# A change to a kernel

A Trainium2 kernel in raw Bass. Each change is traced through the code before it is run; then its result is given, and at the end why.

## The inputs

The reference program's inputs, by name, type and shape:

~~~text
x: float32 [8, 256, 256]
ctx_1024: float32 [8, 120, 256]
mask_1x1xSxS2_ik0: int32 [1, 1, 256, 120]
L0_xattn_w_q: float32 [256, 256]
L0_xattn_w_k: float32 [256, 256]
L0_xattn_w_v: float32 [256, 256]
L0_xattn_w_o: float32 [256, 256]
L0_ffn_gate_w: float32 [256, 64]
L0_ffn_shared_gate_w: float32 [256, 1]
L0_ffn_shared_gate_up_w: float32 [256, 1024]
L0_ffn_shared_down_w: float32 [512, 256]
L0_ffn_expert_gate_up_w: float32 [64, 256, 256]
L0_ffn_expert_down_w: float32 [64, 128, 256]
L1_xattn_W_q: float32 [256, 256]
L1_xattn_b_q: float32 [256]
L1_xattn_W_k: float32 [256, 256]
L1_xattn_b_k: float32 [256]
L1_xattn_W_v: float32 [256, 256]
L1_xattn_b_v: float32 [256]
L1_xattn_W_o: float32 [256, 256]
L1_xattn_b_o: float32 [256]
L1_ffn_gate_weight: float32 [32, 256]
L1_ffn_gate_bias: float32 [32]
L1_ffn_w_gate: float32 [32, 256, 128]
L1_ffn_w_up: float32 [32, 256, 128]
L1_ffn_w_down: float32 [32, 128, 256]
L1_ffn_shared_w_gate: float32 [256, 128]
L1_ffn_shared_w_up: float32 [256, 128]
L1_ffn_shared_w_down: float32 [128, 256]
L1_ffn_anchor_w_gate: float32 [16, 256, 64]
L1_ffn_anchor_w_up: float32 [16, 256, 64]
L1_ffn_anchor_w_down: float32 [16, 64, 256]
~~~

## The kernel

This version passes the check below. Parts that the changes do not touch are left out, as marked.

~~~python
import numpy as np
import concourse.bass as bass
from concourse import mybir
from contextlib import ExitStack
F32 = mybir.dt.float32
I32 = mybir.dt.int32
U32 = mybir.dt.uint32
ALU = mybir.AluOpType
ACT = mybir.ActivationFunctionType
AX = mybir.AxisListType
P = 128
D = 256
NT = 16
NB = 8
SK = 120
H = 16
ROW = 280
E0 = 64
CAP = 128
R1 = 32
NA = 16
E1 = R1 + NA
T1 = 128
TA = 32
K0 = 8
K1 = 7
NEW = 24
BIG = 65536.0
SEG = 17
DUM = R1 * SEG
SEG_A = DUM + 1
DUM_A = SEG_A + NA * SEG
BIG1 = 131072.0
OFF = 30000.0
NEG = -3.0e38
EPS = 1e-5
MAGIC = float(0x5F3759DF)
def constants():
# ... lines 39 to 42 left out
    parts = [
# ... lines 44 to 50 left out
        ("step", np.broadcast_to(np.where(j == 0, -1, P * j)[:, :16], (P, 16))),
        ("nb1", np.broadcast_to(BIG1 - P * (SEG * j + (j >= R1))[:, :E1], (P, E1))),
        ("part", p),
        ("pad", np.full((P, 48), NEG)),
    ]
    at, place, cols = 0, {}, []
# ... lines 57 to 61 left out
class Queues:
    def __init__(self):
        self.lists = {e: [] for e in ("pe", "act", "dve", "pool", "sp")}
        self.count = {}
    def put(self, engine, sem, inc, fn, waits):
        q = self.lists[engine]
        for w in waits:
            for tok in (w if isinstance(w, list) else [w]):
                if tok is not None:
                    q.append(("wait", tok))
        self.count[sem] = self.count.get(sem, 0) + inc
        q.append(("do", fn, sem, inc))
        return (sem, self.count[sem])
    def pe(self, fn, *waits):
        return self.put("pe", "pe", 1, fn, waits)
    def act(self, fn, *waits):
        return self.put("act", "act", 1, fn, waits)
    def dve(self, fn, *waits):
        return self.put("dve", "dve", 1, fn, waits)
    def pool(self, fn, *waits):
        return self.put("pool", "pool", 1, fn, waits)
    def dma(self, sem, fn, *waits, engine="sp"):
        return self.put(engine, sem, 16, fn, waits)
    def wait(self, engine, *waits):
        for tok in waits:
            self.lists[engine].append(("wait", tok))
    def register(self, engine, fn, *waits):
        self.wait(engine, *waits)
        self.lists[engine].append(("register", fn))
    def run(self, engine, eng, sems):
        seen = {}
        for item in self.lists[engine]:
            if item[0] == "wait":
                sem, n = item[1]
# ... lines 96 to 100 left out
            elif item[0] == "set":
                eng.preload_act_table_set(item[1])
            else:
                _, fn, sem, inc = item
                fn(eng).then_inc(sems[sem], inc)
def build(nc, a, out):
    place = constants()[1]
    ncst = sum(n for _, n in place.values())
    buf0 = nc.dram_tensor("buf0", [E0 * P, ROW], F32)
    buf1 = nc.dram_tensor("buf1", [(DUM_A + 1) * P, ROW], F32)
    yb0 = nc.dram_tensor("yb0", [2048 * K0, D], F32)
    yb1 = nc.dram_tensor("yb1", [2048 * 6, D], F32)
    yba = nc.dram_tensor("yba", [2048, D], F32)
# ... lines 114 to 116 left out
    with ExitStack() as ctx:
        def sb(name, shape, dt=F32):
            return ctx.enter_context(nc.sbuf_tensor(name, shape, dt))
        PS = ctx.enter_context(nc.psum_tensor("PS", [P, 8, 512], F32))
        C = sb("C", [P, ncst])
        def cst(name):
            o, n = place[name]
            return C[:, o:o + n]
        ident, upper, ones = cst("ident"), cst("upper"), cst("ones")
        X = sb("X", [P, NT, D])
        H2T = sb("H2T", [P, 2, NT * P])
        HR = sb("HR", [P, 4, ROW])
        WS1 = sb("WS1", [P, 768])
        BX = sb("BX", [P, 4, ROW])
        XT = sb("XT", [P, 3, 2, P])
        SL = sb("SL", [P, 2, P])
        AC = sb("AC", [P, 3, P])
        AT = sb("AT", [P, 2, P])
        YT = sb("YT", [P, 3, D])
        DF = sb("DF", [P, 4])
        WC = sb("WC", [P, 8])
        DI = sb("DI", [P, T1 + TA], I32)
        TE = sb("TE", [P, T1 + TA])
        TI = sb("TI", [P, T1 + TA], I32)
        JK = sb("JK", [P, 2, 2, 8])
        SS_ = sb("SS_", [P, 2, 512])
        AS_ = sb("AS_", [P, 4, 512])
        BO = sb("BO", [1, D])
        BQK = sb("BQK", [P, 4])
        GB = sb("GB", [P, R1])
        WR1 = sb("WR1", [P, 2, R1])
        SIG = sb("SIG", [P, NT])
        ST = sb("ST", [P, 4, 2, 6])
        MV = sb("MV", [P, 4, 2, 2])
        NW = sb("NW", [P, 4, 2, 2])
        MX = sb("MX", [P, 3, 8])
        RC = sb("RC", [P, 2, H])
        T2_ = sb("T2_", [P, 4, 64])
        KEY = sb("KEY", [P, 4, 64])
        SUM = sb("SUM", [P, 2, 64])
        M8 = sb("M8", [P, 4, 8])
        G8 = sb("G8", [P, 4, 4, 8])
        GS = sb("GS", [P, 4, 16])
        R8 = sb("R8", [P, 4, 2, 8])
        IX = sb("IX", [P, 4, 8], U32)
# ... lines 162 to 164 left out
        RI = sb("RI", [P, 4, 8], I32)
        K8 = sb("K8", [P, 4, 8])
        Z = sb("Z", [P, ROW])
        TU = sb("TU", [P, T1 + TA], I32)
        PAD = sb("PAD", [P, E1], I32)
        TOT = sb("TOT", [P, E1])
        TIL = sb("TIL", [P, E1])
        CUM = sb("CUM", [P, E1])
        CNT = sb("CNT", [P, 8])
        CMP = sb("CMP", [P, E1])
        R = sb("R", [P, 32768])
        at = [0]
        def reg(n):
            at[0] += n
            return R[:, at[0] - n:at[0]]
        CT = reg(1920).rearrange("p (c n) -> p c n", c=2)
        VA = reg(NB * H * 17).rearrange("p (b h d) -> p b h d", b=NB, h=H)
        AW1 = reg(4 * 512).rearrange("p (w c n) -> p w c n", w=4, c=2)
        KT = reg(1920).rearrange("p (c n) -> p c n", c=2)
        KBD = reg(4 * 960).rearrange("p (s c n) -> p s c n", s=2, c=2)
        AW0 = reg(4 * 512).rearrange("p (w c n) -> p w c n", w=4, c=2)
        YL = reg(3 * 2048).rearrange("p (s n) -> p s n", s=3)
        lo = at[0]
        HH = reg(2 * 512).rearrange("p (s n d) -> p s n d", s=2, n=2)
        HT = reg(2 * 512).rearrange("p (s c t) -> p s c t", s=2, c=2)
        QT = reg(2 * 512).rearrange("p (s c t) -> p s c t", s=2, c=2)
        SM = reg(3 * 960).rearrange("p (s h k) -> p s h k", s=3, h=8)
        PT = reg(4 * 512).rearrange("p (s h t) -> p s h t", s=4, h=4)
        CX = reg(2 * 256).rearrange("p (s d) -> p s d", s=2)
        CXT = reg(2 * 256).rearrange("p (s c t) -> p s c t", s=2, c=2)
        CAPM = reg(2 * SK).rearrange("p (n k) -> p n k", n=2)
        MSK = reg(2 * SK).rearrange("p (n k) -> p n k", n=2).bitcast(I32)
        MF = reg(2 * SK).rearrange("p (n k) -> p n k", n=2)
        BV = reg(D)
        LG = reg(256).rearrange("p (s e) -> p s e", s=4)
        RP = reg(256).rearrange("p (s e) -> p s e", s=4)
        SEL = reg(256).rearrange("p (s e) -> p s e", s=4)
        EQ = reg(12 * R1).rearrange("p (s n) -> p s n", s=2)
# ... lines 203 to 205 left out
        EWR = R[:, lo - 13824:lo + 4608].rearrange("p (s n) -> p s n", s=NEW)
# ... lines 207 to 209 left out
        WA = R[:, 24576:28672].rearrange("p (l n) -> p l n", l=NA)
        WD = R[0:64, 28672:32768].rearrange("p (l n) -> p l n", l=NA)
        YF = R[:, 0:NT * 1536].rearrange("p (s n) -> p s n", s=NT)
        YA = R[:, 24576:24576 + NT * D].rearrange("p (s n) -> p s n", s=NT)
        def ld(sem, dst, src, *waits, engine="sp"):
            return q.dma(sem, lambda e: e.dma_start(dst, src), *waits, engine=engine)
        def chunks(name):
            return a[name].rearrange("(c p) n -> p c n", p=P)
# ... lines 218 to 220 left out
        def x_load(i):
            t_x[i] = ld(f"l_x{i}", X[:, 4 * i:4 * i + 4, :], x_d[:, 4 * i:4 * i + 4, :])
        names = ["wq0", "wk0", "wv0", "wo0", "wq1", "wk1", "wv1", "wo1"]
        def w_load(i):
            t_w[names[i]] = ld("l_" + names[i], (AW1 if i > 3 else AW0)[:, i % 4, :, :], chunks(names[i]))
        w_load(1)
        t_ct = ld("l_ct", CT, chunks("ctxT"))
# ... lines 228 to 248 left out
        t_bq = q.dve(lambda e: e.tensor_scalar(BQK[:, 0:2], BQK[:, 0:2], 0.25, None, ALU.mult), t_small)
        t_z = q.pool(lambda e: e.memset(Z[:, :], 0.0))
        t_kz = q.pool(lambda e: e.memset(KBD, 0.0))
        t_va1 = q.pool(lambda e: e.memset(VA[:, :, :, 16:17], 1.0))
# ... lines 253 to 258 left out
        def clear(kind, flat, r0, n):
            width = flat.shape[2]
            src = Z[:, 0:width].unsqueeze(1).broadcast_to([P, n, width])
            clr[kind].append(q.dma("z_" + kind, lambda e: e.dma_start(flat[:, r0:r0 + n, :], src), t_z, engine="act"))
        later = [("b0", b0f, r, 8) for r in range(0, 64, 8)] + [("y0", y0f, r, 8) for r in range(0, 128, 8)]
        def clear_some(n):
            for _ in range(n):
                if later:
                    clear(*later.pop(0))
        t_dum = [q.dma("z_dum", lambda e, u=u: e.dma_start(buf1[u * P:u * P + P, :], Z[:, :]), t_z, engine="act")
                 for u in (DUM, DUM_A)]
        t = q.dve(lambda e: e.tensor_scalar(MF, MSK, 0.0, None, ALU.is_equal), t_mask)
# ... lines 271 to 274 left out
        def got(key):
            return free.get(key)
        held = {5: False, 7: False}
        def misc():
            while True:
                for bank in (5, 7):
                    if not held[bank]:
                        held[bank] = True
                        return bank, PS[:, bank, 0:256]
                yield
        def give(bank, t):
            free[("M", bank)] = t
            held[bank] = False
        def got_bank(bank):
            return free.get(("M", bank))
# ... lines 290 to 309 left out
        def mm(e, out_, pairs):
            for i, (l, r) in enumerate(pairs):
                m = e.matmul(out_, l, r, start=(i == 0), stop=(i == len(pairs) - 1))
            return m
        def tr2(e, out_, src):
            e.transpose(out_[:, 0:128], src[:, 0:128], ident)
            return e.transpose(out_[:, 128:256], src[:, 128:256], ident)
        def attention(l, t_kz, x_ready, before, route, rows, behind_it):
            wq, wk, wv, wo = ((AW1 if l else AW0)[:, i, :, :] for i in range(4))
            tw = [t_w[names[4 * l + i]] for i in range(4)]
            kt_t = []
            for c in range(2):
                for half in range(2):
# ... lines 323 to 328 left out
                    if l == 0:
                        t = q.act(lambda e, bank=bank, dst=dst: e.copy(dst, PS[:, bank, 0:480]), t)
                    else:
                        t = q.act(lambda e, bank=bank, dst=dst, c=c: e.activation(
                            dst, PS[:, bank, 0:480], ACT.Identity, bias=BQK[:, 2 + c:3 + c]), t, t_small)
# ... lines 334 to 337 left out
            def prepare(b):
                s = b % 2
                while l and 2 * b + 1 not in xc_t:
                    yield
                h_t[b] = []
                yield from layernorm([2 * b, 2 * b + 1], s, lambda i: HH[:, s, i, :],
                                     [x_ready(2 * b), x_ready(2 * b + 1), got(("HH", s, 0)), got(("HH", s, 1))],
                                     h_t[b])
                while b > 1 and (4 * b - 5, 1) not in s_t:
                    yield
                for h in range(8):
                    kb_t[b] = q.dma(f"kb{s}", lambda e, h=h: e.dma_start(
                        KBD[16 * h:16 * h + 16, s, :, h * SK:h * SK + SK],
                        KT[16 * h:16 * h + 16, :, b * SK:b * SK + SK]), kt_t, t_kz, got(("KBD", s)))
# ... lines 352 to 366 left out
                for c in range(2):
# ... lines 368 to 373 left out
                    if l == 0:
                        t = q.act(lambda e, c=c, m=m: e.activation(
                            QT[:, s, c, :], m, ACT.Copy, scale=0.25), t, got(("QT", s)))
                    else:
                        t = q.act(lambda e, c=c, m=m: e.activation(
                            QT[:, s, c, :], m, ACT.Identity, bias=BQK[:, c:c + 1], scale=0.25),
# ... lines 380 to 389 left out
                if l == 0:
                    t = q.dve(lambda e: e.tensor_copy(dst, src), t, t_va1)
                else:
                    t = q.dve(lambda e: e.tensor_tensor(
                        dst, src, BV[0:SK, :].rearrange("p (h d) -> p h d", h=H), ALU.add), t, t_small, got("VA"))
# ... lines 395 to 397 left out
            def scores(u, half):
                n, c = u // 2, u % 2
                b, s = n // 2, (n // 2) % 2
                while b not in qt_t:
                    step()
                w = (2 * u + half) % 3
                s_t[u, half] = q.pe(lambda e: e.matmul(
                    psum_scores(u, half),
                    QT[:, s, c, (n % 2) * P:(n % 2) * P + P],
                    KBD[:, s, c, half * 480:half * 480 + 480].rearrange("p (h k) -> p h k", h=4),
                    start=True, stop=True), qt_t[b], kb_t[b], got(("S", w)))
                free[("QT", s)] = free[("KBD", s)] = s_t[u, half]
            def psum_scores(u, half):
                return PS[:, (2 * u + half) % 3, :].rearrange("p (h k) -> p h k", k=P)[:, :, 0:SK]
            def cap(u, half):
                n, z = u // 2, u % 3
                s_t[u, half] = q.dve(lambda e: e.scalar_tensor_tensor(
                    out=SM[:, z, 4 * half:4 * half + 4, :], in0=psum_scores(u, half), scalar=-1.0e9,
                    in1=CAPM[:, n % 2, :].unsqueeze(1).broadcast_to([P, 4, SK]),
                    op0=ALU.max, op1=ALU.min), s_t[u, half], t_cap, got(("SM", z)))
                free[("S", (2 * u + half) % 3)] = s_t[u, half]
            def highest(u, half):
                z, hs = u % 3, slice(4 * half, 4 * half + 4)
                src = SM[:, z, hs, :] if l == 0 else psum_scores(u, half)
                mx_t[u, half] = q.dve(lambda e: e.tensor_reduce(
                    MX[:, z, hs], src, AX.X, ALU.max, negate=True), s_t[u, half], got(("MX", z)))
            def exps(u, half):
                z = u % 3
                src = SM[:, z, 4 * half:4 * half + 4, :] if l == 0 else psum_scores(u, half)
                for i in range(4):
                    h = 4 * half + i
                    t = q.act(lambda e, h=h, i=i: e.activation(
                        SM[:, z, h, :], src[:, i, :], ACT.Exp, bias=MX[:, z, h:h + 1]), mx_t[u, half],
                        got(("SM", z)) if l else None)
                ex_t[u, half] = t
                free[("MX", z)] = t
                if l:
                    free[("S", (2 * u + half) % 3)] = t
            def turn(u, half):
                z = u % 3
                def go(e):
                    for i in range(4):
                        m = e.transpose(PS[0:SK, 3 + half, i * P:i * P + P], SM[:, z, 4 * half + i, :], ident)
                    return m
                pt_t[u, half] = q.pe(go, ex_t[u, half], got(("PT", half)))
                free[("SM", z)] = pt_t[u, half]
            def turned(u, half):
                r = 2 * (u % 2) + half
                src = PS[0:SK, 3 + half, :].rearrange("p (h t) -> p h t", h=4)
                if l == 1 and half == 1:
                    t = q.dve(lambda e: e.tensor_copy(PT[0:SK, r, :, :], src), pt_t[u, half], got(("PTS", r)))
                else:
                    t = q.act(lambda e: e.copy(PT[0:SK, r, :, :], src), pt_t[u, half], got(("PTS", r)))
                free[("PT", half)] = pt_t[u, half] = t
            def values(u):
                n, c = u // 2, u % 2
                b = n // 2
                def go(e):
                    for i in range(8):
                        h = 8 * c + i
                        m = e.matmul(PS[:, 6, h * 17:h * 17 + 17], PT[0:SK, 2 * (u % 2) + i // 4, i % 4, :],
                                     VA[0:SK, b, h, :], start=True, stop=True)
                    return m
                t = q.pe(go, pt_t[u, 0], pt_t[u, 1], v_t[b], got("O"))
                free[("PTS", 2 * (u % 2))] = free[("PTS", 2 * (u % 2) + 1)] = t
                free["VA"] = c_t[n] = t
            def divide(n):
                s = n % 2
                O = PS[:, 6, 0:272].rearrange("p (h d) -> p h d", h=H)
                t = q.dve(lambda e: e.reciprocal(RC[:, s, :], O[:, :, 16]), c_t[n])
                t = q.dve(lambda e: e.tensor_tensor(
                    CX[:, s, :].rearrange("p (h d) -> p h d", h=H), O[:, :, 0:16],
                    RC[:, s, :].unsqueeze(2).broadcast_to([P, H, 16]), ALU.mult), t, got(("CX", s)))
                free["O"] = c_t[n] = t
                active.append(finish(n))
            def finish(n):
# ... lines 474 to 485 left out
                bank, m = yield from misc()
                def go(e):
                    pairs = [(CXT[:, s, k, :], wo[:, k, :]) for k in range(2)]
                    if l == 1:
                        pairs.append((ones[0:1, :], BO[0:1, :]))
                    return mm(e, m, pairs)
                t = q.pe(go, t, tw[3], got_bank(bank), t_small if l else None)
                free[("CXT", s)] = t
                yield
# ... lines 495 to 501 left out
            def behind(ns):
                for n in ns:
                    while n > 3 and (n - 4) not in hr_left:
                        yield
                made = []
                yield from layernorm(ns, 2 + (ns[0] // 2 + (ns[0] == NT - 1)) % 2, lambda i: HR[:, ns[i] % 4, 0:D],
                                     [x_t[n] for n in ns] + [got(("HR", n % 4)) for n in ns], made)
                for n, t in zip(ns, made):
                    h2_t[n] = t
                    active.append(per_tile(n))
# ... lines 512 to 527 left out
            def step():
                for g in list(active):
                    try:
                        next(g)
                    except StopIteration:
                        active.remove(g)
            NU = 2 * NT
            LEAD = 9
            def main(u, slot):
                here, v, ahead = 0 <= u < NU, u - 1, 0 <= u + 1 < NU
                if slot == 0:
                    if ahead:
                        scores(u + 1, 0)
                    if here:
                        cap(u, 0) if l == 0 else highest(u, 0)
                elif slot == 1:
                    if 0 <= u - 2 < NU:
                        values(u - 2)
                    if here:
                        highest(u, 0) if l == 0 else exps(u, 0)
                elif slot == 2:
                    if 0 <= v < NU:
                        turn(v, 0)
                    if here:
                        if l == 0:
                            cap(u, 1)
                            exps(u, 0)
                        else:
                            highest(u, 1)
                elif slot == 3:
# ... lines 558 to 562 left out
                    if here:
                        highest(u, 1) if l == 0 else exps(u, 1)
                elif slot == 4:
                    if 0 <= v < NU:
                        turned(v, 1)
                    if 0 <= u - 2 < NU and u % 2:
                        divide((u - 2) // 2)
                    if here and l == 0:
                        exps(u, 1)
            for u in range(-LEAD, NU + 2):
                if u % 4 == (-LEAD) % 4 and (u + LEAD) // 4 < NB:
                    active.append(prepare((u + LEAD) // 4))
                for slot in range(6):
# ... lines 576 to 615 left out
        def position(n, width, sel):
            bank, m = yield from misc()
            PO = m[:, 0:width]
            t = q.pe(lambda e: mm(e, PO, [(upper, sel), (ones, SUM[:, n % 2, 0:width])]),
                     sel_t[n], sum_t[n], got_bank(bank))
            yield
            return t, bank, PO
        def rows0(n):
# ... lines 624 to 638 left out
            for k in range(K0):
                free[("HR", n % 4)] = q.dma(f"sc{n % 4}", lambda e, k=k: e.indirect_dma_start(
                    out=buf0[:, :], out_offset=bass.IndirectOffsetOnAxis(
                        ap=RI[:, n % 4, k:k + 1].bitcast(U32), axis=0),
                    in_=HR[:, n % 4, :], in_offset=None, bounds_check=E0 * P - 1, oob_is_err=False),
                    t, w_t[n], clr["b0"][-1], engine="pool")
        def matches(i, scalar, *waits):
            s = i % 2
# ... lines 647 to 657 left out
        def put_back(i, t, idx_t, w_tok, yb, bound):
            s = i % 3
            t = q.act(lambda e: e.activation(YT[:, s, :], PS[:, 4 + i % 2, 0:256], ACT.Copy, scale=WC[:, i % 8:i % 8 + 1]),
                      t, w_tok, got(("YT", s)))
            free[("Y", i % 2)] = free[("WC", i % 8)] = t
            free[("YT", s)] = q.dma(f"yt{s}", lambda e: e.indirect_dma_start(
                out=yb[:, :], out_offset=bass.IndirectOffsetOnAxis(ap=DI[:, i:i + 1].bitcast(U32), axis=0),
                in_=YT[:, s, :], in_offset=None, bounds_check=bound, oob_is_err=False),
                t, idx_t, engine="pool")
            return free[("YT", s)]
        def shared(nchunk, gate, up, down, w_tok, add, ybanks, before):
# ... lines 669 to 702 left out
        def barrier_banks():
            return [v for k, v in free.items() if v and (k == "O" or isinstance(k, tuple) and k[0] in (
                "S", "PT", "M", "shg", "shy", "T", "GU", "Y", "T2"))]
        attention(0, t_kz, lambda n: t_x[n // 4], iter(()), route0, rows0, lambda x_t: iter(()))
# ... lines 707 to 713 left out
        def e0_load(i):
            s = (i + 10) % NEW
            t1 = ld(f"ew{s}", EWR[:, s, 0:512].rearrange("p (c n) -> p c n", c=2),
                    a["egu"][i].rearrange("(c p) n -> p c n", p=P), a_done if 8 <= i < NEW else None, k_done if 14 <= i < NEW else None, got(("EW", s)))
            return [t1, ld(f"ew{s}", EWR[:, s, 512:768], a["ed"][i])]
        ew_t = {i: e0_load(i) for i in range(NEW)}
        def add0(n, bank, t):
            return q.dve(lambda e: e.scalar_tensor_tensor(
                out=X[:, n, :], in0=PS[:, bank, 0:256], scalar=SIG[:, n:n + 1], in1=X[:, n, :],
                op0=ALU.mult, op1=ALU.add), t, got(("SIG", n)))
# ... lines 724 to 729 left out
        def bx_load(i, buf, *waits):
            return ld(f"bx{i % 4}", BX[:, i % 4, :], buf[i * P:i * P + P, :], *waits,
                      got(("BXp", i % 4)), got(("BXd", i % 4)))
        def stage_a(i, bx_t, scalar, *waits):
            s = i % 2
            t = q.pe(lambda e: tr2(e, PS[:, s, 0:256], BX[:, i % 4, 0:D]), bx_t[i], got(("T", s)))
            free[("BXp", i % 4)] = t
            t = q.dve(lambda e: e.tensor_copy(XT[:, i % 3, :, :], PS[:, s, 0:256].rearrange("p (c t) -> p c t", c=2)),
                      t, got(("XT", i % 3)))
            free[("T", s)] = t
            return t, matches(i, scalar, bx_t[i], *waits)
# ... lines 741 to 743 left out
        for i in range(E0 + 3):
# ... lines 745 to 748 left out
            if 0 <= i - 1 < E0:
                j = i - 1
                s = j % 2
                def go(e, j=j, s=s):
                    for o in range(2):
                        m = mm(e, PS[:, 2 + s, o * P:o * P + P],
                               [(EWR[:, (j + 10) % NEW, k * 256 + o * P:k * 256 + o * P + P], XT[:, j % 3, k, :])
                                for k in range(2)])
                    return m
                t = q.pe(go, xt_t[j], ew_t[j], got(("GU", s)))
                free[("XT", j % 3)] = t
                t1 = q.act(lambda e, s=s: e.activation(SL[:, s, :], PS[:, 2 + s, 0:P], ACT.Silu), t, got(("SL", s)))
# ... lines 761 to 764 left out
            if 0 <= i - 3 < E0:
# ... lines 766 to 771 left out
                sp0.append(put_back(j, t, mt_t[j][1], mt_t[j][0], yb0, 2048 * K0 - 1)
                           if j else put_back(j, t, [mt_t[j][1], clr["y0"][-1]], mt_t[j][0], yb0, 2048 * K0 - 1))
                if j + NEW < E0:
                    ew_t[j + NEW] = e0_load(j + NEW)
# ... lines 776 to 782 left out
        def y_add():
            loads = {}
            def load(n):
                loads[n] = ld(f"yl{n % 3}", YL[:, n % 3, :], yv[n * P:n * P + P, :], scat_y0, got(("YL", n % 3)))
            for n in range(3):
                load(n)
            for n in range(NT):
                yl = YL[:, n % 3, :]
                add = q.dve if n < 3 and n != 1 else q.pool
                t = add(lambda e, yl=yl: e.tensor_tensor(
                    yl[:, 0:1024], yl[:, 0:1024], yl[:, 1024:2048], ALU.add), loads[n])
                for w in (512, 256):
                    t = add(lambda e, yl=yl, w=w: e.tensor_tensor(
                        yl[:, 0:w], yl[:, 0:w], yl[:, w:2 * w], ALU.add), t)
                t = add(lambda e, yl=yl, n=n: e.tensor_tensor(
                    X[:, n, :], X[:, n, :], yl[:, 0:256], ALU.add), t, x0_done)
                free[("YL", n % 3)] = t
                xc_t[n] = t
                if n + 3 < NT:
                    load(n + 3)
                for _ in range(7):
                    yield
            for g in (4, 5):
                w1_load(g, [free[("YL", i)] for i in range(3)] + e0_done, "sp")
        x0_done = sh_t
        t_sum1 = q.dve(lambda e: e.memset(SUM[:, :, :], 0.0))
        sum_t.clear()
        sum_t[0] = t_sum1
        free.pop(("SUM", 0), None)
        free.pop(("SUM", 1), None)
        pos_t = {}
        def route1(n):
            s, z = n % 4, n % 2
            hr = HR[:, n % 4, :]
            bank, m = yield from misc()
            t = q.pe(lambda e: mm(
                e, m[:, 0:R1], [(H2T[:, k, n * P:n * P + P], WR1[:, k, :]) for k in range(2)]),
                h2T_t[n], t_small, got_bank(bank))
            td = q.act(lambda e: e.copy(hr[:, 264:272], cst("d1")[:, 8 * n:8 * n + 8]), got(("HR", n % 4)))
            sco, scb, mk = T1_[:, s, 0:R1], T2_[:, s, 0:R1], KEY[:, s, 0:40]
            idf, gs = hr[:, 256:264], GS[:, s, 0:10]
            yield
            t = q.act(lambda e: e.activation(sco, m[:, 0:R1], ACT.Exp, scale=-1.0), t)
            give(bank, t)
            tk = q.dve(lambda e: e.tensor_copy(mk[:, R1:40], cst("pad")[:, 0:8]))
            yield
            t = q.dve(lambda e: e.tensor_scalar(sco, sco, 1.0, None, ALU.add), t)
            yield
            t_sco = q.dve(lambda e: e.reciprocal(sco, sco), t)
            yield
            t_scb = q.dve(lambda e: e.tensor_tensor(scb, sco, GB[:, :], ALU.add), t_sco)
            yield
            for g in range(4):
                tg = q.dve(lambda e, g=g: e.max(G8[:, s, g, :], scb[:, 8 * g:8 * g + 8]), t_scb)
            yield
            t = q.dve(lambda e: e.tensor_tensor(GS[:, s, 0:4], G8[:, s, :, 0], G8[:, s, :, 1], ALU.add), tg, t_gs)
            yield
            tm = q.dve(lambda e: e.max(M8[:, s, :], gs), t)
            yield
            t = q.dve(lambda e: e.tensor_copy(R8[:, s, 0, 0:2], M8[:, s, 0:2]), tm, t_r8)
            yield
            t = q.dve(lambda e: e.match_replace(RP[:, s, 0:10], R8[:, s, 0, :], gs, -1.0e38), t)
            yield
            t = q.dve(lambda e: e.tensor_tensor(CNTG[:, s, :], RP[:, s, 0:4], GS[:, s, 0:4], ALU.is_equal), t)
            yield
            t = q.dve(lambda e: e.scalar_tensor_tensor(
                out=mk[:, 0:R1].rearrange("p (g k) -> p g k", g=4),
                in0=CNTG[:, s, :].unsqueeze(2).broadcast_to([P, 4, 8]), scalar=-1.0e30,
                in1=scb.rearrange("p (g k) -> p g k", g=4), op0=ALU.mult, op1=ALU.add), t)
            yield
            tm = q.dve(lambda e: e.max(M8[:, s, :], mk), t, tk)
            yield
            t = q.dve(lambda e: e.tensor_copy(R8[:, s, 1, 0:6], M8[:, s, 0:6]), tm)
            ti = q.dve(lambda e: e.max_index(IX[:, s, :], M8[:, s, :], mk), tm)
            yield
            t = q.dve(lambda e: e.match_replace(RP[:, s, 16:56], R8[:, s, 1, :], mk, -2.0e38), t)
            tc = q.dve(lambda e: e.tensor_copy(idf[:, 0:6], IX[:, s, 0:6]), ti, got(("HR", n % 4)))
            ta = q.dve(lambda e: e.tensor_scalar(AX1[:, s, :], IX[:, s, 0:1], 1, None,
                                                 ALU.logical_shift_right), ti)
            yield
            ts = q.dve(lambda e: e.tensor_tensor(
                SEL[:, s, 0:R1], RP[:, s, 16:16 + R1], mk[:, 0:R1], ALU.not_equal), t)
            tc2 = q.dve(lambda e: e.tensor_copy(SC1[:, s, 4:5], AX1[:, s, :]), ta)
            eq = EQ[:, z, :].rearrange("p (k e) -> p k e", k=6)
            t = q.dve(lambda e: e.tensor_tensor(
                eq, idf[:, 0:6].unsqueeze(2).broadcast_to([P, 6, R1]),
                cst("iota")[:, 0:R1].unsqueeze(1).broadcast_to([P, 6, R1]), ALU.is_equal), tc)
            yield
            sel_t[n] = [ts, q.dve(lambda e: e.tensor_scalar(
                SEL[:, s, R1:E1], cst("iota")[:, 0:NA], SC1[:, s, 4:5], None, ALU.is_equal), tc2)]
            t = q.dve(lambda e: e.tensor_tensor(
                eq, eq, sco.unsqueeze(1).broadcast_to([P, 6, R1]), ALU.mult), t)
            tc3 = q.dve(lambda e: e.tensor_scalar(idf[:, 6:7], SC1[:, s, 4:5], float(R1), None, ALU.add), tc2)
            yield
            t = q.dve(lambda e: e.tensor_reduce(EW8[:, s, 0:6], eq, AX.X, ALU.add), t)
            tc4 = q.dve(lambda e: e.memset(idf[:, 7:8], -1.0))
            tw_ = q.dve(lambda e: e.memset(hr[:, 278:280], 0.1))
            yield
            t2 = q.dve(lambda e: e.tensor_reduce(SC1[:, s, 1:2], EW8[:, s, 0:6], AX.X, ALU.add), t)
            yield
            t2 = q.dve(lambda e: e.tensor_scalar(SC1[:, s, 1:2], SC1[:, s, 1:2], 1e-20, None, ALU.add), t2)
            yield
            t2 = q.dve(lambda e: e.reciprocal(SC1[:, s, 2:3], SC1[:, s, 1:2]), t2)
            yield
            t2 = q.dve(lambda e: e.tensor_scalar(
                hr[:, 272:278], EW8[:, s, 0:6], SC1[:, s, 2:3], 0.2, ALU.mult, ALU.mult), t2)
            w_t[n] = [tc, tc3, tc4, t2, tw_, td, ts, h2T_t[n], h2_t[n]]
        def rows1(n):
            s, w = n % 4, n % 2
            t, bank, PO = yield from position(n, E1, SEL[:, s, 0:E1])
            t2 = q.dve(lambda e: e.tensor_tensor(T2_[:, s, 0:E1], cst("nb1"), PO, ALU.subtract), t)
            give(bank, t2)
            sum_t[n + 1] = q.dve(lambda e: e.tensor_tensor(
                SUM[:, 1 - w, 0:E1], SUM[:, w, 0:E1], SEL[:, s, 0:E1], ALU.add), sel_t[n], sum_t[n], t)
            yield
            t = q.dve(lambda e: e.tensor_tensor(KEY[:, s, 0:E1], SEL[:, s, 0:E1], T2_[:, s, 0:E1], ALU.mult), t2)
            yield
            t = q.dve(lambda e: e.max(K8[:, s, :], KEY[:, s, 0:E1]), t)
            yield
            t = q.dve(lambda e: e.tensor_scalar(
                RI[:, s, :], K8[:, s, :], -1.0, BIG1, ALU.mult, ALU.add), t, got(("HR", s)))
            for k in range(K1):
                free[("HR", s)] = q.dma(f"sd{s}", lambda e, k=k: e.indirect_dma_start(
                    out=buf1[:, :], out_offset=bass.IndirectOffsetOnAxis(
                        ap=RI[:, s, k:k + 1].bitcast(U32), axis=0),
                    in_=HR[:, s, :], in_offset=None, bounds_check=(DUM_A + 1) * P - 1, oob_is_err=False),
                    t, w_t[n], engine="pool")
        w1_t = {}
        def w1_load(g, waits, engine, first=0, n=4):
            es = slice(4 * g + first, 4 * g + first + n)
            for k in range(2):
                for o, nm in enumerate(("w1g", "w1u")):
                    ld(f"w1_{g}", W1[:, es, k * 256 + o * P:k * 256 + o * P + P],
                       a[nm][es, k * P:k * P + P, :].rearrange("e p n -> p e n"), waits, engine=engine)
            w1_t[g] = ld(f"w1_{g}", W1[:, es, 512:768], a["w1d"][es].rearrange("e p n -> p e n"), engine=engine)
        def wa_load(g, waits, engine):
            ls = slice(4 * g, 4 * g + 4)
            for k in range(2):
                for o, nm in enumerate(("wag", "wau")):
                    ld(f"wa_{g}", WA[:, ls, k * P + o * 64:k * P + o * 64 + 64],
                       a[nm][ls, k * P:k * P + P, :].rearrange("l p n -> p l n"), waits, engine=engine)
            w1_t["a", g] = ld(f"wa_{g}", WD[:, ls, :], a["wad"][ls].rearrange("l p n -> p l n"), engine=engine)
        def add1(n, bank, t):
            return q.dve(lambda e: e.tensor_tensor(X[:, n, :], PS[:, bank, 0:256], X[:, n, :], ALU.add), t)
        sg1 = WS1[:, 0:256].rearrange("p (c n) -> p c n", c=2)
        su1 = WS1[:, 256:512].rearrange("p (c n) -> p c n", c=2)
        def tail(x_t):
            while NT - 1 not in x_t:
                yield
            old = [v for k, v in free.items() if isinstance(k, tuple) and k[0] in ("KBD", "CXT", "KT", "YL")] + [free["VA"]]
            for g in range(4):
                w1_load(g, old, "sp")
            yield from shared(1, lambda k, i: sg1[:, k, :], lambda k, i: su1[:, k, :], lambda i: WS1[:, 512:768],
                              t_small, add1, (4, 6), lambda: [v for v in barrier_banks() if v not in misc_now()])
        def misc_now():
            return [free.get(("M", b)) for b in (5, 7)]
        CNTG = sb("CNTG", [P, 4, 4])
        q.lists["act"].append(("set", "natural_log_exp_and_others"))
        attention(1, t_kz, lambda n: xc_t[n], y_add(), route1, rows1, tail)
        scat1 = [free[("HR", i)] for i in range(4)]
        clear_some(100)
        PO = PS[:, 7, 0:E1]
        t = q.pe(lambda e: mm(e, PO, [(ones, SUM[:, 0, 0:E1])]), sum_t[NT], got_bank(7))
        tt = q.dve(lambda e: e.tensor_copy(TOT[:, :], PO), t)
        free[("M", 7)] = tt
        hh_done = [free[("HH", i, j)] for i in range(2) for j in range(2)]
        PADF = R[:, lo + E1 * 16:lo + E1 * 17]
        t = q.dve(lambda e: e.tensor_tensor(PADF[:, :], TOT[:, :], cst("nb1"), ALU.subtract), tt, hh_done)
        t_pad = q.dve(lambda e: e.tensor_scalar(PAD[:, :], PADF[:, :], BIG1, None, ALU.add), t)
        CM3 = R[:, lo:lo + E1 * 16].rearrange("p (e j) -> p e j", j=16)
        t = q.dve(lambda e: e.tensor_tensor(
            CM3, TOT[:, :].unsqueeze(2).broadcast_to([P, E1, 16]),
            cst("step").unsqueeze(1).broadcast_to([P, E1, 16]), ALU.is_gt), tt, hh_done)
        t_done = t = q.dve(lambda e: e.tensor_reduce(TIL[:, :], CM3, AX.X, ALU.add), t)
        part, two = cst("part"), []
        for i, (es, top, first, dummy) in enumerate(((slice(0, R1), R1 - 1, 0, DUM), (slice(R1, E1), NA - 1, SEG_A, DUM_A))):
            two.append([es, top, first, dummy, CNT[:, 4 * i:4 * i + 4],
                        q.dve(lambda e, es=es: e.tensor_tensor_scan(
                            CUM[:, es], ones[:, 0:es.stop - es.start], TIL[:, es], 0.0, ALU.mult, ALU.add), t)])
        for v in two:
            es, c = v[0], v[4]
            t = q.dve(lambda e, es=es, c=c: e.tensor_scalar(
                CMP[:, es], CUM[:, es], part, 0.0, ALU.is_le, ALU.add, accum_out=c[:, 0:1]), v[5])
            v.append(q.dve(lambda e, es=es, c=c: e.scalar_tensor_tensor(
                out=PADF[:, es], in0=CUM[:, es], scalar=part, in1=TIL[:, es], op0=ALU.is_le, op1=ALU.mult,
                accum_out=c[:, 1:2]), v[5], t_pad))
            v.append(t)
        t_tab = []
        for es, top, first, dummy, c, _, t_ex, t_n in two:
            t = q.dve(lambda e, c=c: e.tensor_scalar(
                c[:, 2:3], c[:, 0:1], float(SEG), c[:, 1:2], ALU.mult, ALU.subtract), t_ex, t_n)
            t = q.dve(lambda e, c=c, first=first: e.tensor_scalar(
                c[:, 2:3], c[:, 2:3], part, float(first), ALU.add, ALU.add), t)
            t_tab.append(q.dve(lambda e, c=c, dummy=dummy: e.tensor_scalar(
                c[:, 2:3], c[:, 2:3], float(dummy), None, ALU.min), t))
            t_tab.append(q.dve(lambda e, c=c, top=top: e.tensor_scalar(
                c[:, 3:4], c[:, 0:1], float(top), None, ALU.min), t_n))
        q.wait("pe", *barrier_banks())
        NTL = T1 + TA
        def tiles(e):
            for o, col in ((0, 3), (NTL, 2)):
                e.matmul(PS[:, 0, o:o + T1], CNT[:, col:col + 1].broadcast_to([P, P]), ident, start=True, stop=True)
                m = e.matmul(PS[:, 0, o + T1:o + NTL], CNT[:, col + 4:col + 5].broadcast_to([P, P]), ident[:, 0:TA],
                             start=True, stop=True)
            return m
        t = q.pe(tiles, t_tab)
        t_tu = q.dve(lambda e: e.tensor_copy(TU[:, :], PS[:, 0, NTL:2 * NTL]), t)
        t_ti = q.dve(lambda e: e.tensor_copy(TI[:, :], PS[:, 0, 0:NTL]), t)
        t_te = q.dve(lambda e: e.tensor_copy(TE[:, 0:T1], PS[:, 0, 0:T1]), t)
        t_te = q.dve(lambda e: e.tensor_scalar(TE[:, T1:NTL], PS[:, 0, T1:NTL], float(R1), None, ALU.add), t)
        pad_t = {}
        def pad(x):
            def go(e):
                r = e.value_load(PAD[0:1, x:x + 1], min_val=0, max_val=DUM_A * P)
                return e.dma_start(buf1[bass.ds(r, P), :], Z[:, :])
            pad_t[x] = q.dma(f"pad{x % 8}", go, t_pad, t_z)
        for x in range(8):
            pad(x)
        a1_done = [v for k, v in free.items() if isinstance(k, tuple) and k[0] in (
            "SM", "PTS", "CXT", "CX", "QT", "KBD", "HH", "HT", "YL", "KT")] + [free["VA"], t_done] + t_tab
        sh1_t = free["shared"]
        q.wait("sp", *a1_done)
        q.wait("act", *a1_done)
        q.wait("pe", t_tu, t_ti, t_te, *barrier_banks())
        bx_t, xt_t, mt_t, ac_t, at_t, sp1 = {}, {}, {}, {}, {}, []
        reg_v, reg_u = {}, {}
        def width(i):
            return P if i < T1 else 64
        def bx1_load(i):
            q.register("sp", lambda e: reg_u.update({i: e.value_load(TU[0:1, i:i + 1], min_val=0, max_val=DUM_A)}), t_tu)
            def go(e):
                return e.dma_start(BX[:, i % 4, :], buf1.rearrange("(u p) r -> u p r", p=P)[
                    bass.ds(reg_u[i], 1), :, :].rearrange("a p r -> (a p) r"))
            last = i if i < R1 else R1 - 1
            if i >= T1:
                last = R1 + min(i - T1, NA - 1)
            bx_t[i] = q.dma(f"bx{i % 4}", go, t_tu, scat1, t_dum, [pad_t[x] for x in range(last + 1)],
                            got(("BXp", i % 4)), got(("BXd", i % 4)))
        for i in range(4):
            bx1_load(i)
        yv1 = yb1.rearrange("(t k) d -> t (k d)", k=6)
        yf_t, xf_t = {}, {}
        def yf_load(n):
            yf_t[n] = ld(f"yf{n}", YF[:, n, :], yv1[n * P:n * P + P, :], routed_done)
        def yf_add(n):
            yl = YF[:, n, :]
            t = q.dve(lambda e: e.tensor_tensor(yl[:, 0:768], yl[:, 0:768], yl[:, 768:1536], ALU.add), yf_t[n])
            t1 = q.dve(lambda e: e.tensor_tensor(X[:, n, :], X[:, n, :], yl[:, 512:768], ALU.add), t, sh1_t)
            t2 = q.dve(lambda e: e.tensor_tensor(yl[:, 0:256], yl[:, 0:256], yl[:, 256:512], ALU.add), t)
            xf_t[n] = q.dve(lambda e: e.tensor_tensor(X[:, n, :], X[:, n, :], yl[:, 0:256], ALU.add), t1, t2)
        for i in range(NTL + 3):
            if i < NTL:
                q.register("pe", lambda e, i=i: reg_v.update({i: e.value_load(
                    TI[0:1, i:i + 1], min_val=0, max_val=(R1 if i < T1 else NA) - 1)}))
                xt_t[i], mt_t[i] = stage_a(i, bx_t, TE[:, i:i + 1], t_te)
                if i + 4 < NTL:
                    bx1_load(i + 4)
                if i + 8 < E1:
                    pad(i + 8)
                if i in (0, 3, 6, 9):
                    w1_load(6 + i // 6, a1_done, "act", 2 * (i // 3 % 2), 2)
                if i in (30, 42, 54, 66):
                    wa_load((i - 30) // 12, a1_done, "act")
            if 0 <= i - 1 < NTL:
                j = i - 1
                s = j % 2
                w = width(j)
                def go(e, j=j, s=s, w=w):
                    r = reg_v[j]
                    src = W1 if j < T1 else WA
                    for k in range(2):
                        m = e.matmul(PS[:, 2 + s, 0:2 * w], XT[:, j % 3, k, :],
                                     src[:, bass.ds(r, 1), k * 2 * w:(k + 1) * 2 * w].rearrange("p a n -> p (a n)"),
                                     start=(k == 0), stop=(k == 1))
                    return m
                t = q.pe(go, xt_t[j], w1_t[min(j // 4, 7)] if j < T1 else [w1_t["a", g] for g in range(4)], got(("GU", s)))
                free[("XT", j % 3)] = t
                t1 = q.act(lambda e, s=s, w=w: e.activation(SL[:, s, 0:w], PS[:, 2 + s, 0:w], ACT.Silu), t,
                           got(("SL", s)))
                t = q.dve(lambda e, s=s, w=w: e.tensor_tensor(
                    AC[:, s, 0:w], SL[:, s, 0:w], PS[:, 2 + s, w:2 * w], ALU.mult), t1, got(("AC", s)))
                free[("GU", s)] = free[("SL", s)] = t
                ac_t[j] = t
            if 0 <= i - 2 < NTL:
                j = i - 2
                s = j % 2
                w = width(j)
                t = q.pe(lambda e, s=s, w=w: e.transpose(PS[0:w, 6 + s, 0:P], AC[:, s, 0:w], ident), ac_t[j],
                         got(("T2", s)))
                free[("AC", s)] = t
                t = q.act(lambda e, s=s, w=w: e.copy(AT[0:w, s, :], PS[0:w, 6 + s, 0:P]), t, got(("AT", s)))
                free[("T2", s)] = t
                at_t[j] = t
            if 0 <= i - 3 < NTL:
                j = i - 3
                s = j % 2
                w = width(j)
                def go(e, j=j, s=s, w=w):
                    src = W1[:, bass.ds(reg_v[j], 1), 512:768] if j < T1 else WD[:, bass.ds(reg_v[j], 1), :]
                    return e.matmul(PS[:, 4 + s, 0:256], AT[0:w, s, :], src.rearrange("p a n -> p (a n)"),
                                    start=True, stop=True)
                t = q.pe(go, at_t[j], got(("Y", s)))
                free[("AT", s)] = t
                free["E1"] = t
                yb, bound = (yb1, 2048 * 6 - 1) if j < T1 else (yba, 2047)
                sp1.append(put_back(j, t, mt_t[j][1], mt_t[j][0], yb, bound))
                if j == T1 - 1:
                    routed_done = [t] + sp1[-3:]
            n = (i - T1 - 4) // 2
            if i - T1 - 4 >= 0 and i % 2 == 0 and n < NT:
                yf_load(n)
                if n >= 2:
                    yf_add(n - 2)
        yva = yba.rearrange("(n p) d -> p n d", p=P)
        last = [free["E1"]] + sp1[-3:]
        ya_t = [ld(f"ya{g}", YA[:, 4 * g:4 * g + 4, :], yva[:, 4 * g:4 * g + 4, :], last) for g in range(4)]
        for n in range(NT - 2, NT):
            yf_add(n)
        for g in range(4):
            ns = slice(4 * g, 4 * g + 4)
            t = q.dve(lambda e, ns=ns: e.tensor_tensor(X[:, ns, :], X[:, ns, :], YA[:, ns, :], ALU.add),
                      ya_t[g], [xf_t[n] for n in range(4 * g, 4 * g + 4)])
            t_out = ld("out", out_d[:, ns, :], X[:, ns, :], t, engine="act")
        q.wait("act", t_out)
        sems = {name: ctx.enter_context(nc.semaphore("s_" + name)) for name in q.count}
        block = ctx.enter_context(nc.Block())
        @block.sync
        def _(e):
            q.run("sp", e, sems)
        @block.gpsimd
        def _(e):
            q.run("pool", e, sems)
        @block.scalar
        def _(e):
            q.run("act", e, sems)
        @block.vector
        def _(e):
            q.run("dve", e, sems)
        @block.tensor
        def _(e):
            q.run("pe", e, sems)
def kernel(**inputs):
    import concourse.bacc as _bacc
    from concourse.bass_utils import run_bass_kernel_spmd as _run
    g = {k: np.asarray(v) for k, v in inputs.items()}
    c = np.ascontiguousarray
    arrays = {
        "x": g["x"],
        "cst": constants()[0],
        "ctxT": c(g["ctx_1024"].reshape(NB * SK, D).T),
        "mask": c(g["mask_1x1xSxS2_ik0"].reshape(256, SK)),
        "wq0": c(g["L0_xattn_w_q"].T), "wk0": c(g["L0_xattn_w_k"].T),
        "wv0": c(g["L0_xattn_w_v"].T), "wo0": c(g["L0_xattn_w_o"].T),
        "wq1": g["L1_xattn_W_q"], "wk1": g["L1_xattn_W_k"],
        "wv1": g["L1_xattn_W_v"], "wo1": g["L1_xattn_W_o"],
        "bqk": np.concatenate([g["L1_xattn_b_q"].reshape(2, P).T, g["L1_xattn_b_k"].reshape(2, P).T], 1),
        "bv": g["L1_xattn_b_v"], "bo": g["L1_xattn_b_o"],
        "gate0": np.concatenate([g["L0_ffn_gate_w"], g["L0_ffn_shared_gate_w"]], 1),
        "sgu0": g["L0_ffn_shared_gate_up_w"], "sd0": g["L0_ffn_shared_down_w"],
        "egu": g["L0_ffn_expert_gate_up_w"], "ed": g["L0_ffn_expert_down_w"],
        "gate1": c(g["L1_ffn_gate_weight"].T), "gbias": g["L1_ffn_gate_bias"],
        "w1g": g["L1_ffn_w_gate"], "w1u": g["L1_ffn_w_up"], "w1d": g["L1_ffn_w_down"],
        "sg1": g["L1_ffn_shared_w_gate"], "su1": g["L1_ffn_shared_w_up"], "sd1": g["L1_ffn_shared_w_down"],
        "wag": g["L1_ffn_anchor_w_gate"], "wau": g["L1_ffn_anchor_w_up"], "wad": g["L1_ffn_anchor_w_down"],
    }
    nc = _bacc.Bacc("TRN2", target_bir_lowering=False, num_devices=1)
    feed, args = {}, {}
    for name, v in arrays.items():
        v = np.ascontiguousarray(v)
        feed["in_" + name] = v
        args[name] = nc.dram_tensor("in_" + name, v.shape, mybir.dt.from_np(v.dtype), kind="ExternalInput").ap()
    out = nc.dram_tensor("out_0", (NB, 256, D), F32, kind="ExternalOutput").ap()
    build(nc, args, out)
    r = _run(nc, [feed], core_ids=[0])
    return r.results[0]["out_0"]
~~~

## The check

Each version is built for the chip and then run in the instruction-level simulator with its race detector on. The run must end, and the outputs must be finite and agree with the reference within bounds. A version can fail by a data race, a semaphore race, a deadlock, NaN or inf, wrong values, a read of memory that it has not written, or a refusal by the build. The simulator fills memory that was never written with NaN and refuses most reads of bytes that still belong to an earlier tile.

## Change 1, to the kernel above

~~~diff
--- before.py
+++ after.py
@@ -991,13 +991,13 @@
         t_te = q.dve(lambda e: e.tensor_copy(TE[:, 0:T1], PS[:, 0, 0:T1]), t)
         t_te = q.dve(lambda e: e.tensor_scalar(TE[:, T1:NTL], PS[:, 0, T1:NTL], float(R1), None, ALU.add), t)
         pad_t = {}
-        def pad(x):
+        def pad(x, engine="sp"):
             def go(e):
                 r = e.value_load(PAD[0:1, x:x + 1], min_val=0, max_val=DUM_A * P)
                 return e.dma_start(buf1[bass.ds(r, P), :], Z[:, :])
-            pad_t[x] = q.dma(f"pad{x % 8}", go, t_pad, t_z)
-        for x in range(8):
-            pad(x)
+            pad_t[x] = q.dma(f"pad{x % 32}", go, t_pad, t_z, engine=engine)
+        for x in range(16):
+            pad(x, "sp" if x < 8 else "act")
         a1_done = [v for k, v in free.items() if isinstance(k, tuple) and k[0] in (
             "SM", "PTS", "CXT", "CX", "QT", "KBD", "HH", "HT", "YL", "KT")] + [free["VA"], t_done] + t_tab
         sh1_t = free["shared"]
@@ -1037,8 +1037,10 @@
                 xt_t[i], mt_t[i] = stage_a(i, bx_t, TE[:, i:i + 1], t_te)
                 if i + 4 < NTL:
                     bx1_load(i + 4)
-                if i + 8 < E1:
-                    pad(i + 8)
+                if i < 16:
+                    pad(16 + i, "act" if i % 2 else "sp")
+                if i >= 32 and i % 5 == 0 and 32 + (i - 35) // 5 < E1:
+                    pad(32 + (i - 35) // 5)
                 if i in (0, 3, 6, 9):
                     w1_load(6 + i // 6, a1_done, "act", 2 * (i // 3 % 2), 2)
                 if i in (30, 42, 54, 66):
~~~

### Trace

1. The diff, hunk by hunk.
   - `pad` gains `engine="sp"`. Its semaphore name changes from `pad{x % 8}` to `pad{x % 32}`, and the engine goes to `q.dma`.
   - The first batch grows from pads 0..7 on sp to pads 0..15, with 8..15 on act. It touches `PAD`, `Z` and `buf1`.
   - In the tile loop, `pad(i + 8)` is replaced by `pad(16 + i, ...)` for i < 16 (odd i on act), and by `pad(32 + (i - 35) // 5)` on sp for i >= 32 with i % 5 == 0.

2. Which pads are emitted, and how often? The first loop gives 0..15. Trips 0..15 give 16..31, where trip 0 gives 16 (sp), trip 1 gives 17 (act) and trip 15 gives 31 (act). The third form starts at i = 35 with 32 + 0 = 32; i = 40 gives 33, i = 70 gives 39, i = 75 gives 40 and i = 110 gives 47. At i = 115 the value is 48, and 48 < `E1` = 48 is false. No multiple of 5 lies in 32..34, so the floor division never goes negative. Each of the 48 pads is emitted exactly once.

3. Does every `pad_t[x]` exist when a load lists it? `bx1_load(i)` builds `[pad_t[x] for x in range(last + 1)]` at emission.
   - Before the loop, loads 0..3 need pads 0..3.
   - At trip i, `bx1_load(i + 4)` precedes the pad line. Trip 11 emits load 15, which needs pads 0..15 from the first batch. Trip 12 emits load 16, which needs pad 16 from trip 0. Trip 27 emits load 31, which needs pad 31 from trip 15.
   - Loads 32..127 use `last` = 31.
   - Trip 124 emits load 128 with `last` = 32, and pad 32 came at trip 35. Trip 139 emits load 143 with `last` = 47, and pad 47 came at trip 110.
   There is no missing key and no load emitted ahead of its pad.

4. Does a load wait for every pad whose rows it reads? `step[0]` is -1, and `TIL` counts steps below `TOT`, so every expert has at least one tile. Tile i < 128 therefore belongs to an expert no higher than i, capped at 31; anchor tile 128 + k belongs to an anchor no higher than k, capped at 15. The list in step 3 covers those. The new schedule changes when pads are issued but leaves the list alone.

5. Can a pad now write rows that an already issued load reads? `PAD` = TOT + 128 * (17 * j + (j >= 32)). With TOT at most 2048, a pad ends by row 2176 of its segment, which is exactly 17 tiles.
   - Expert 31 ends at tile 543, just short of `DUM` = 544.
   - Anchor 0 starts at tile 545 = `SEG_A`.
   - Anchor 15 ends just before `DUM_A` = 817.
   So pads 32..47, issued during trips 35..110, touch only anchor segments, and their first reader is load 128 at trip 124. The routed loads in flight then read routed segments or `DUM`. Pads 8..31 likewise touch only their own experts, whose readers wait. Two pads running from sp and act at once write disjoint segments. Scatters into `buf1` write ranks below TOT and pads write from TOT upward, so the rows differ whichever finishes first.

6. Semaphore sharing is the serious question. Sixteen pairs share a name: x and x + 32 for x = 0..15, with tokens 16 and 32. The Trainium skill's DMA page warns that two DMAs in flight on one semaphore can meet a wait early, since each engine posts its own increment. Can pad 32 be in flight while pad 0 is? Pad 32 is on sp, emitted at trip 35. The sp list already holds load 31 (trip 27), which waits for all of pads 0..31 at their full counts. sp therefore cannot issue pad 32 before `pad0` has reached 16. The last pair is pad 15 (act) and pad 47 (sp, trip 110): load 15 on sp waited for `pad15` at 16 long before. Every second increment is issued after the first is complete and observed by the same queue, even where the first came from act.

7. What of later waits for the old value, for example load 40 listing (`pad0`, 16) after pad 32 was issued? `run` keeps `seen` per engine, and its wait branch is partly left out. The fact that closes this without those lines is that `pad0` had already reached 16 before pad 32 could issue, so a repeated wait for 16 is met by pad 0 alone. Load 128 lists (`pad0`, 32), which needs both full sets of increments.

8. Deadlock through the act queue? Pads 8..15 sit on act after all of layer 1's attention and `clear_some(100)`, and before `q.wait("act", *a1_done)`. Their waits are `t_pad` and `t_z`. `t_pad` is a dve result from `TOT`, `tt` and `hh_done`, whose producers were emitted earlier, so none lies behind these pads on act. In the loop, pad 31 on act follows trip 14's act work, which concerns tiles up to about 11. Load 31 on sp waits for it, but those tiles never wait for load 31. Load 17 at trip 13 waits for act's trip 1, which also points backward. No cycle forms.

9. Are the act operands legal and written? `go` uses `e.value_load(PAD[0:1, x:x + 1])` and `e.dma_start` on whichever engine it is given. The skill allows plain DMAs from ACT as HWDGE. `PAD` is int32 and written once, by the instruction giving `t_pad`; `Z` is written once, under `t_z`. Both tokens are waited for in `put` ahead of the `do` item, so the register read follows them. The later overwrite of `PADF` leaves `PAD` alone. The range 0..`DUM_A * P` plus 128 rows fits `buf1`.

10. Semaphore total: pad names rise from 8 to 32. The printed names include 24 `ew`, 16 `yf`, 8 `w1_`, 8 attention weights, and 4 each of `bx`, `sc`, `sd`, `wa_`, `ya` and `l_x`, plus a few singles and the engine counters. With 32 pads that is roughly 130 to 140, and a few sit in left-out lines. The skill gives 256 per core, of which some are reserved, so 24 more likely fit.

11. Weighing. No place led to a fault. The riskiest new access is pad 40..47 on sp raising semaphores that act's pads 8..15 raised first; it is closed by the full list `[pad_t[x] for x in range(last + 1)]` on sp's loads before trip 35. A small risk remains in unseen lines of `run` and in builder treatment of one DMA semaphore raised from two queues. The forecast is that the version passes.

Verdict before the run: it passes the check (chance of passing: 90 in 100).

### Result

The version passed the check.

## Why change 1 passed

A near version failed with a semaphore race:

~~~text
SemaphoreRace: SP (I-23207) waits for semaphore $184 s_pad1 >= 16, which can be met by SP (I-686) (incremented it to 16) and also by Activation (I-7781) (incremented it to 32): on hardware the wait may pass after either.
~~~

From that version to this one:

~~~diff
--- before.py
+++ after.py
@@ -996,5 +996,5 @@
                 r = e.value_load(PAD[0:1, x:x + 1], min_val=0, max_val=DUM_A * P)
                 return e.dma_start(buf1[bass.ds(r, P), :], Z[:, :])
-            pad_t[x] = q.dma(f"pad{x % 16}", go, t_pad, t_z, engine=engine)
+            pad_t[x] = q.dma(f"pad{x % 32}", go, t_pad, t_z, engine=engine)
         for x in range(16):
             pad(x, "sp" if x < 8 else "act")
~~~

The easiest break was a pad semaphore raised again while its first increment might be unfinished and SP might still be waiting for 16. The name `pad{x % 32}` pairs only x with x + 32. Pads 32 to 47 are on SP, from trip 35 on. By then SP has passed the waits of load 31, emitted at trip 27. Its list `[pad_t[x] for x in range(last + 1)]` covers pads 0 to 31. Each second increment therefore follows an SP wait for the first, even where ACT issued the first (pads 8 to 15).

The near version used `pad{x % 16}`. There pads 1 and 17 shared `s_pad1`. Pad 17 is issued by ACT in trip 1, and in the printed lines nothing before it on ACT waits for pad 1's increment or for SP to have passed `s_pad1 >= 16`. The message names that: SP's I-686 raises the semaphore to 16, Activation's I-7781 to 32. These are likely pads 1 and 17, and I-23207 is likely SP's wait for load 1.

The rule, a wait that different increments can meet, comes from the message; the check's text names only a semaphore race. The skill's DMA page gives the chip side: two DMAs in flight on one semaphore can let a wait pass before the earlier has landed. Chip behaviour was not run.

The trace in hindsight. The forecast was right. Step 6 decided it: the pairs x and x + 32, and load 31's waits on SP before pad 32. Its counts hold: sixteen pairs, trips 27, 35 and 110.

Step 8 is false in "trip 14's act work, which concerns tiles up to about 11". Trip 14 emits on ACT the Silu of tile 13, the `AT` copy of tile 12 and the `put_back` of tile 11, so the printed work reaches tile 13. The conclusion stands, since load 31 is not needed by those tiles.

Step 7 set aside the left-out wait branch of `run`, and step 10 estimated a total that has unseen parts. The pass settles that the build had enough semaphores and that the check accepts one DMA semaphore raised from ACT and then SP when a wait separates them.

To carry over. When DMAs that rotate over a few semaphores are split between two queues, check for each reused name that the second increment is ordered after the first increment, or after every wait for the first count. A wait for the first count by the issuer of the second is enough, as SP's is here, even where other engines wait too.
